# A change to a kernel

A Trainium2 kernel in raw Bass. Each change is traced through the code before it is run; then its result is given, and at the end why.

## The inputs

From the reference program:

~~~python
kernel_name = 'mk_flamingo_gated_d4_seqx_r8_a27d3c'
~~~

The reference program's inputs, by name, type and shape:

~~~text
x: float32 [32, 128, 128]
ctx_1024: float32 [32, 128, 128]
mask_BxSxS2_ff0: float32 [32, 128, 128]
mask_BxS2_ik0: int32 [32, 128]
g_xattn: float32 [4]
g_ffn: float32 [4]
L0_xattn_wq: float32 [128, 128]
L0_xattn_bq: float32 [128]
L0_xattn_wk: float32 [128, 128]
L0_xattn_bk: float32 [128]
L0_xattn_wv: float32 [128, 128]
L0_xattn_bv: float32 [128]
L0_xattn_wo: float32 [128, 128]
L0_xattn_bo: float32 [128]
L0_ffn_w1: float32 [512, 128]
L0_ffn_w2: float32 [128, 512]
L1_ffn_w_gate: float32 [512, 128]
L1_ffn_w_up: float32 [512, 128]
L1_ffn_w_down: float32 [128, 512]
L2_xattn_w_q: float32 [128, 128]
L2_xattn_w_kv: float32 [128, 16]
L2_xattn_w_concat: float32 [128, 128]
L2_ffn_switch_w: float32 [128, 8]
L2_ffn_switch_b: float32 [8]
L2_ffn_w1: float32 [8, 128, 512]
L2_ffn_b1: float32 [8, 512]
L2_ffn_w2: float32 [8, 512, 128]
L2_ffn_b2: float32 [8, 128]
L3_xattn_WQ: float32 [128, 128]
L3_xattn_WK: float32 [128, 128]
L3_xattn_WV: float32 [128, 128]
L3_xattn_WO: float32 [128, 128]
L3_ffn_W_exp: float32 [128, 512]
L3_ffn_b_exp: float32 [512]
L3_ffn_up_weights: float32 [9, 256, 2, 2]
L3_ffn_up_bias: float32 [512]
L3_ffn_down_weights: float32 [9, 256, 2, 2]
L3_ffn_W_con: float32 [512, 128]
L3_ffn_b_con: float32 [128]
L3_ffn_down_bias: float32 [128]
~~~

## The kernel

This version passes the check below. Parts that the changes do not touch are left out, as marked.

~~~python
from contextlib import ExitStack
import concourse.bass as bass
from concourse import mybir
ALU = mybir.AluOpType
ACT = mybir.ActivationFunctionType
AX = mybir.AxisListType
F32 = mybir.dt.float32
BF16 = mybir.dt.bfloat16
F16 = mybir.dt.float16
I32 = mybir.dt.int32
P = 128
NT = 32
NH, DH = 16, 8
NG, HG = 4, 4
NPART = 3
HR = 32
QT = 4
NQ = NT // QT
NP = NT // 2
HID = 512
NC = HID // P
NE = 8
NS = NT + NE
GC = 8
RW = P + 1
REGION = NT * P
ROWS = NE * REGION + NE * P
RING = 8
ROUTE_RING = 16
STAGES = 9
EPS = 1e-5
MAGIC = 1.5 * 2.0 ** 23
HALF_ZERO = 1536.0
TO_HALF = MAGIC + 0x6600
QMAX = 127.0
NEG = -1e9
SCORE_SCALE = DH ** -0.5
L1_SCALE = P ** -0.5
LOOP_FROM = 4
LAST_PHASE = "F3"
ORDER = ["L0", "F0", "L1", "F1", "L2", "F2", "L3", "F3"]
def gated_layers(nc, A, out, q_scratch, v_scratch, o_scratch, slot_in, slot_out):
    phases = ORDER[:ORDER.index(LAST_PHASE) + 1]
    ctx = ExitStack()
    with ctx:
        def sb(name, shape, dt=F32):
            return ctx.enter_context(nc.sbuf_tensor(name, shape, dt))
        def sem(name):
            return ctx.enter_context(nc.semaphore(name))
        bank_pair = [ctx.enter_context(nc.psum_tensor(f"bank{2 * i}{2 * i + 1}", [P, 2, 512], F32)) for i in range(4)]
        bank = [bank_pair[i // 2][:, i % 2, :] for i in range(8)]
# ... lines 52 to 137 left out
        VALS = 2 * QT
        VW = 32
# ... lines 140 to 144 left out
        ones_bf = sb("ones_bf", [P, P], BF16)
# ... lines 146 to 166 left out
        ranks = late[:, at + 96:at + 224].rearrange("p (b n t e) -> p b n t e", b=2, n=2, e=NE)
        starts = late[:, at + 224:at + 224 + (QT + 1) * NE].rearrange("p (t e) -> p t e", e=NE)
        dest = late[:, at + 264:at + 328].rearrange("p (b t e) -> p b t e", b=2, e=NE)
# ... lines 170 to 173 left out
        hot = sb("hot", [P, 2, QT, NE], BF16)
# ... lines 175 to 180 left out
        earlier = sb("earlier", [P, P], BF16)
# ... lines 182 to 194 left out
        expert_rows = nc.dram_tensor("expert_rows", (ROWS, RW), F32).ap()
        token_rows = nc.dram_tensor("token_rows", (1 + NT * P + NS * P, P), F32).ap()
# ... lines 197 to 212 left out
        def S(name):
            name = shared_name(name)[0]
            if name not in s:
                s[name] = sem(name)
            return s[name]
        def wait(eng, name, value):
            if not isinstance(value, int) or value > 0:
                eng.wait_ge(S(name), value + shared_name(name)[1])
                if not isinstance(value, int) and eng.engine in (nc.sync.engine, nc.gpsimd.engine):
                    eng.sem_inc(S("sp_passed" if eng.engine == nc.sync.engine else "pool_passed"), 1)
        def up_to(value, most):
            return min(value, most) if isinstance(value, int) else value
        def live(u, n=NT):
            return not isinstance(u, int) or 0 <= u < n
        def each_tile(eng, body, lead=1, tail=1, n=NT, loop_from=LOOP_FROM):
            for t in range(-lead, loop_from):
                body(t, t % 2)
            loop_to = n - max(2, 2 * ((lead + 1) // 2))
            with eng.Fori(loop_from, loop_to - 1, 2) as i:
                body(i, 0)
                body(i + 1, 1)
            for t in range(loop_to, n + tail):
                body(t, t % 2)
        def tile_of(buf, t):
            return buf[:, bass.ds(t * P, P)]
        def column(buf, t):
            return buf[:, bass.ds(t, 1)]
        def over_blocks(ap, n):
            return ap.unsqueeze(1).broadcast_to([ap.shape[0], n, ap.shape[1]])
        ATT = {"L0": dict(number=0, gate=0, lag=4), "L2": dict(number=1, gate=2, lag=2),
               "L3": dict(number=2, gate=3, lag=2)}
        LAST_ROUTED = NT - QT
        SPLIT_BY_POOL = ("L0", "L3")
        X_LEAD = 10
        NORMS = {"F0": 0, "L1": NT, "F1": 2 * NT, "L2": 3 * NT, "L3": 4 * NT, "F3": 5 * NT}
        SIZES_FROM, SCALES_IN, QUANTISED_FROM = 9, 15, 17
        TENSOR_BETWEEN = {12: range(-X_LEAD, -5), 13: (-5,), 14: (-4, -3)}
        SCALAR_BETWEEN = {11: range(-X_LEAD, -6), 12: (-6, -5), 13: (-4, -3)}
        R_XT, R_HOT, R_RANK, R_ROW = 7, 10, 11, 12
        PROJECT = 10
        CHUNKS = ((0, 1), (1, 3), (3, 5), (5, 8))
        def chunk_of(quad_no):
            return [first <= quad_no < last for first, last in CHUNKS].index(True)
        def iterations(layer):
            return range(-1 - PROJECT if layer == "L0" else -X_LEAD, NT + (R_ROW - QT + 1 if layer == "L2" else ATT[layer]["lag"]))
        def quad_done(t, after):
            return (t - after) // QT if (t - after) % QT == 0 and 0 <= (t - after) // QT < NQ else None
        def quad(t, lead):
            return (t + lead) // QT if (t + lead) % QT == 0 and 0 <= t + lead < NT else None
        def past(eng, name, n):
            if n > 0:
                eng.wait_ge(S(name), n)
        def xt_bank(layer, u):
            return bank[5 if layer == "F0" and u < 3 else 6]
        def bit_pairs(layer):
            return NP if layer == "F1" else 0
        def low_halves(ap):
            return ap.bitcast(F16).rearrange("p (f two) -> p two f", two=2)[:, 0, :]
        SET_IDENT, SET_VALS = 5, 9
        block = ctx.enter_context(nc.Block())
        @block.sync
        def _(sp):
            tok = "b s d -> s b d"
            def layer0_weight(i, name):
                sp.dma_start(l0_nat[:, i, :], A[name]).then_inc(S("w_l0"), 16)
            def chunk_load(c):
                first, last = CHUNKS[c]
                b, columns = slice(QT * first, QT * last), slice(QT * first * P, QT * last * P)
                sp.dma_start(x[:, columns].rearrange("p (b d) -> p b d", d=P),
                             A["x"][b].rearrange(tok)).then_inc(S(f"chunk_in{c}"), 16)
                if c == 0:
                    layer0_weight(2, "L0_xattn_wv")
                    layer0_weight(1, "L0_xattn_wk")
                    layer0_weight(3, "L0_xattn_wo")
                sp.dma_start(context[:, columns].rearrange("p (b d) -> p b d", d=P),
                             A["ctx_1024"][b].rearrange(tok)).then_inc(S(f"ctx_in_o_back{c}"), 16)
# ... lines 289 to 291 left out
            def row(name):
                return A[name].unsqueeze(0).broadcast_to([P, A[name].shape[0]])
            def later_weights():
                for n in range(2):
                    sp.wait_ge(S(f"q_out_slot_in{n}"), 16 * NQ // 2)
                sp.dma_start(l2_wq[:, :], A["L2_xattn_w_q"]).then_inc(S("w_att"), 16)
                for i in range(2):
# ... lines 299 to 378 left out
            if "F2" in phases:
# ... lines 380 to 385 left out
                for s_no in range(NS):
                    if s_no >= RING:
                        sp.wait_ge(S(f"G_back{s_no % 4}"), 16 * ((s_no - RING) // 4 + 1))
                    sp.wait_ge(S(f"q_out_slot_in{s_no % 2}"), 16 * (NQ // 2 + s_no // 2))
                    row = sp.value_load(row_int[0:1, s_no:s_no + 1], min_val=0, max_val=ROWS - P)
                    sp.dma_start(slot_x[:, s_no % RING, :], expert_rows[bass.ds(row, P), :]
# ... lines 392 to 403 left out
            def store(t, p):
                u = t - 1
                if live(u):
                    wait(sp, done, u + 1 + before)
                    sp.dma_start(out[bass.ds(u, 1)].rearrange("u s d -> (u s) d"),
                                 tile_of(x, u)).then_inc(S("stored"), 16)
# ... lines 410 to 412 left out
        def _(pool):
            n_set = 0
            def const(ins):
                nonlocal n_set
                n_set += 1
                ins.then_inc(S("pool_set"), 1)
            def settle():
                pool.wait_ge(S("pool_set"), n_set)
# ... lines 421 to 449 left out
            def link(ins, last=True):
                nonlocal n_link
                n_link += 1
                ins.then_inc(S("pool_link"), 1)
                if last:
                    pool.wait_ge(S("pool_link"), n_link)
# ... lines 456 to 469 left out
            def norms(stats_before, first, last, keep_scale=False):
                pool.wait_ge(S("stats"), stats_before + last)
                norm_of(first, last - first, keep_scale)
                pool.sem_inc(S("norms"), last - first)
# ... lines 474 to 477 left out
            pool.wait_ge(S("bo"), 1)
            pool.wait_ge(S("a_xn"), NQ)
            pool.tensor_tensor(x[:, :].rearrange("p (t d) -> p t d", d=P),
                               x[:, :].rearrange("p (t d) -> p t d", d=P), over_blocks(bo_row[:, :], NT),
                               ALU.add).then_inc(S("x_bo"), 1)
            def butterfly_weights(n):
                src = A["L3_ffn_up_weights"][n] if n < STAGES else A["L3_ffn_down_weights"][2 * STAGES - 1 - n]
                pool.dma_start(bf_w[:, n % 2, :],
                               src.rearrange("k i j -> (k i j)").unsqueeze(0).broadcast_to([P, 1024])
                               ).then_inc(S(f"bf_in{n % 2}"), 16)
# ... lines 488 to 493 left out
                def half(b, h):
                    if up:
                        return bf_up[:, b].rearrange("p m (n two s) -> p two m n s", two=2, s=w_n)[:, h]
                    return bf_dn[:, b].rearrange("p (n two s) -> p two n s", two=2, s=w_n)[:, h]
                def tmp(j):
                    if up:
                        return bf_t[:, j, :].rearrange("p (m n s) -> p m n s", m=2, s=w_n)
                    return bf_t[:, j, 0:HID // 2].rearrange("p (n s) -> p n s", s=w_n)
# ... lines 502 to 546 left out
            def quantised_weight(i, operation):
                own, inverse = quant_src[i], quant_inv[:, i:i + 1]
                if i == 0:
                    pool.wait_ge(S("wscale"), 1)
                if operation == 0:
                    link(pool.tensor_scalar(own, own, inverse, MAGIC, ALU.mult, ALU.add))
                elif operation == 1:
                    link(pool.tensor_scalar(own, own, -MAGIC, 1.0, ALU.add, ALU.mult))
                else:
                    pool.tensor_scalar(quant_bf0[:, i, :] if i < 2 else quant_bf[:, i - 2, :], own, 1.0, -1.0,
                                       ALU.min, ALU.max).then_inc(S("wq_ready"), 1)
# ... lines 558 to 593 left out
            if "F2" in phases:
                def norm_of_quad(c):
                    pool.wait_ge(S("stats"), NT * 5 + QT * (c + 1))
                    norm_of(QT * c, QT)
                    past(pool, f"scattered_{c % 4}", 16 * QT * (c // 4))
                    for w in range(QT * c, QT * c + QT):
                        pool.tensor_scalar(ring[:, w % ROUTE_RING, 0:P], tile_of(x, w), rstd[:, w:w + 1], shift[:, w:w + 1],
                                           ALU.mult, ALU.add).then_inc(S("R_xn"), 1)
                def rows_of_quad(c):
                    pool.wait_ge(S("R_cnt"), c + 1)
                    first = starts_0[:, :] if c == 0 else starts[:, QT, :]
                    link(pool.tensor_copy(starts[:, 0, :], first))
                    for j in range(QT):
                        link(pool.tensor_tensor(starts[:, j + 1, :], starts[:, j, :], ranks[:, c % 2, 1, j, :], ALU.add))
                    link(pool.tensor_tensor(dest[:, c % 2, :, :], ranks[:, c % 2, 0, :, :], starts[:, 0:QT, :], ALU.add))
                    link(pool.tensor_tensor(dest[:, c % 2, :, :], dest[:, c % 2, :, :], hot[:, c % 2, :, :], ALU.mult))
                    pool.sem_inc(S("R_start"), 1)
                def scatter(c):
                    if c == 0:
                        pool.wait_ge(S("zeroed"), 16 * NE)
                    first = c % 4 * QT
                    past(pool, f"scattered_{c % 4}", 16 * QT * (c // 4))
                    link(pool.iota(ring[:, first:first + QT, P:RW], [[P, QT], [1, 1]], base=1 + QT * P * c,
                                   channel_multiplier=1, allow_small_or_imprecise_dtypes=True))
                    pool.wait_ge(S("R_dest"), c + 1)
                    for t in range(QT * c, QT * c + QT):
                        pool.indirect_dma_start(
                            out=expert_rows, out_offset=bass.IndirectOffsetOnAxis(ap=dest_int[:, t:t + 1], axis=0),
                            in_=ring[:, t % ROUTE_RING, :], in_offset=None).then_inc(S(f"scattered_{c % 4}"), 16)
                for c in range(NQ + 1):
                    if c < NQ:
                        norm_of_quad(c)
                    if c >= 1:
                        rows_of_quad(c - 1)
                        scatter(c - 1)
                pool.iota(column_no, [[-HR, HG], [1, P]], base=0, channel_multiplier=0,
                          allow_small_or_imprecise_dtypes=True).then_inc(S("fut"), 1)
                for s_no in range(NS):
                    pool.wait_ge(S("G_yo"), s_no + 1)
                    pool.indirect_dma_start(
                        out=token_rows, out_offset=bass.IndirectOffsetOnAxis(
                            ap=slot_row_int[:, s_no:s_no + 1], axis=0),
                        in_=slot_y[:, s_no % 4, :], in_offset=None).then_inc(S(f"G_back{s_no % 4}"), 16)
            pool.wait_ge(S("wT_out"), 2)
            for first, last in ((0, 4), (4, 8), (8, 16), (16, NT)):
                norms(6 * NT, first, last, keep_scale=True)
            beside_last_attention()
        @block.scalar
        def _(act):
            def row(name):
                return A[name].unsqueeze(0).broadcast_to([P, A[name].shape[0]])
# ... lines 645 to 652 left out
            def project(c):
                n = c + 1
                if live(n, NQ):
                    act.wait_ge(S("a_norm"), chunk_of(n) + 1)
                    past(act, "a_xt", n - 1)
# ... lines 658 to 661 left out
                    m.then_inc(S("a_xn"), 1)
                if live(c, NQ):
                    act.wait_ge(S("a_xt"), c + 1)
                    past(act, "a_qp", 2 * (c - 1))
                    act.activation(xnT_ahead[:, c % 2, :], bank[c % 2], ACT.Copy).then_inc(S("a_xe"), 1)
                    if c < NQ // 2:
                        act.activation(contextT[:, QT * P * c:QT * P * (c + 1)], bank[2 + c % 2], ACT.Copy
                                       ).then_inc(S("a_ctxT"), 1)
            def quantised_layers_weight(i):
                name = ("L0_ffn_w1", "L0_ffn_w2", "L1_ffn_w_gate", "L1_ffn_w_up", "L1_ffn_w_down")[i]
                if i in (1, 4):
                    act.dma_start(quant_src[i], A[name]).then_inc(S("w_quant"), 16)
                else:
                    act.dma_start(quant_src[i].rearrange("p (c d) -> p c d", d=P),
                                 A[name].rearrange("(c p) d -> p c d", p=P)).then_inc(S("w_quant"), 16)
            def attention(layer):
                number, own, lag = ATT[layer]["number"], layer != "L0", ATT[layer]["lag"]
                tiles, quads = number * NT, number * NQ
                own_quads = quads - NQ
                if not own:
                    act.wait_ge(S("one_head"), 1)
                def quad_bank(c):
                    return bank[2] if own and c == 0 else bank[5]
                def exponentials(u, g):
                    act.wait_ge(S("t_s2"), 2 * (tiles + u) + g + 1)
                    past(act, "t_pv", 2 * (tiles + u - 1) + g + 1)
                    act.activation(probs[:, 2 * g:2 * g + 2, :, :].rearrange("k g i q -> k (g i q)"),
                                   bank_pair[1][:, :, :].rearrange("k g f -> k (g f)"),
                                   ACT.Exp).then_inc(S("t_ex"), 1)
                def one_head_keys(c, i):
                    if i == 0:
                        past(act, "t_s1", 2 * (tiles + QT * (c - 1)))
                        if layer == "L3" and c < 2:
                            act.wait_ge(S("B_res"), (c + 1) * NT // 2)
                        act.wait_ge(S("t_kn"), quads + c + 1)
                    act.activation(k_one[:, c % 2, i, :], k_all[:, c % 2, :], ACT.Copy, scale=one_head[:, i:i + 1]
                                   ).then_inc(S("t_k1"), 1)
                def one_head_queries(c, i):
                    past(act, "t_s2", 2 * (tiles + QT * (c - 1)))
                    act.wait_ge(S("t_qa"), quads + c + 1)
                    act.activation(q_one[:, c % 2, i, :], q_all[:, c % 2, :], ACT.Copy, scale=one_head[:, i:i + 1]
                                   ).then_inc(S("t_q23" if i >= 2 else "t_q01"), 1)
                def iteration(t):
                    c = quad(t, 5)
                    if c is not None:
                        past(act, "t_s1", 2 * (tiles + QT * (c - 1)))
                        act.wait_ge(S("t_qp" if own else "t_xt"), (own_quads if own else 0) + c + 1)
                        act.activation(q_all[:, c % 2, :], quad_bank(c), ACT.Copy, scale=SCORE_SCALE
                                       ).then_inc(S("t_qa"), 1)
                    c = quad(t, 4)
                    if own and c is not None:
                        past(act, "t_s2", 2 * (tiles + QT * (c - 1)))
                        act.wait_ge(S("t_kp"), quads + c + 1)
# ... lines 715 to 718 left out
                    c = quad(t, 2)
                    if own and c is not None:
                        act.wait_ge(S("t_vp"), own_quads + c + 1)
                        past(act, "t_pv", 2 * (tiles + QT * (c - 1)))
                        act.activation(vals[:, c % 2 * QT:c % 2 * QT + QT, :, 0:DH].rearrange("k j h d -> k (j h) d"),
                                       quad_bank(c).rearrange("k (f d) -> k f d", d=DH), ACT.Copy).then_inc(S("t_ve"), 1)
                    if own and quad(t, 4) is not None:
                        one_head_keys(quad(t, 4), 0)
                    if quad(t, 3) is not None and (own or t > -3):
                        one_head_keys(quad(t, 3), 2)
                    if live(t):
                        exponentials(t, 0)
                    if not own and quad(t, 4) is not None and t > -3:
                        one_head_keys(quad(t, 4), 0)
                    u = t - 1
# ... lines 734 to 750 left out
                    c = quad(t, 6)
                    if own and c is not None:
                        act.wait_ge(S("t_xt"), quads + c + 1)
                        past(act, "t_qp", own_quads + c)
                        act.activation(xnT_quad[:, :], quad_bank(c), ACT.Copy).then_inc(S("t_xe"), 1)
                    u = t + X_LEAD
                    if own and live(u):
                        past(act, "t_xt", quads + u // QT)
                        act.wait_ge(S("norms"), NORMS[layer] + u + 1)
                        act.activation(xn_quad[:, u % QT, :], x[:, u * P:(u + 1) * P], ACT.Identity,
                                       bias=shift[:, u:u + 1], scale=rstd[:, u:u + 1]).then_inc(S("t_xn"), 1)
                    if quad(t, 4) is not None and (own or t > -3):
                        one_head_keys(quad(t, 4), 1)
                    if quad(t, 3) is not None and (own or t > -3):
                        one_head_keys(quad(t, 3), 3)
                    if layer in SPLIT_BY_POOL and quad(t, 2) is not None:
                        one_head_queries(quad(t, 2), 0)
                    if quad(t, 2) is not None:
# ... lines 769 to 780 left out
            def run(layer):
                iteration = attention(layer)
                for t in iterations(layer):
                    iteration(t)
# ... lines 785 to 854 left out
            if "F2" in phases:
                act.wait_ge(S("R_hot"), NQ)
                act.activation(gate_exp, off_max, ACT.Exp).then_inc(S("R_exp"), 1)
                act.wait_ge(S("R_b1"), 1)
# ... lines 859 to 891 left out
        def _(pe):
            pe.wait_ge(S("pool_set"), SET_IDENT)
            def fill_wait(n, b=7):
                for _ in range(n):
                    pe.matmul(bank[b], ones_bf[:, :], over_blocks(ones_bf[:, :], HG), start=True, stop=True)
            pe.wait_ge(S("w_l0"), 64)
            for i in range(4):
                m = pe.transpose(bank[7][:, i * P:(i + 1) * P], l0_nat[:, i, :], ident[:, :])
            m.then_inc(S("wT"), 1)
            def project(c):
                n = c + 1
                if live(n, NQ):
                    pe.wait_ge(S("a_xn"), n + 1)
                    pe.wait_ge(S(f"ctx_in_o_back{chunk_of(n)}"), 16)
# ... lines 906 to 911 left out
                    m.then_inc(S("a_xt"), 1)
                if live(c, NQ):
                    pe.wait_ge(S("a_xe"), c + 1)
                    pe.wait_ge(S("a_ctxT"), c + 1)
# ... lines 916 to 930 left out
            def attention(layer):
                number, own = ATT[layer]["number"], layer != "L0"
                lag, masked = ATT[layer]["lag"], layer == "L3"
                tiles, quads = number * NT, number * NQ
                own_tiles, own_quads = tiles - NT, quads - NQ
                pe.wait_ge(S("pool_set"), SET_VALS)
                pe.wait_ge(S("fut"), 5)
# ... lines 938 to 944 left out
                def quad_bank(c):
                    return bank[2] if own and c == 0 else bank[5]
# ... lines 947 to 950 left out
                def group(buf, u, g):
                    at = slice(u % QT * P, u % QT * P + P)
                    rows = slice(HR * g, HR * g + HR)
                    return buf[rows, u // QT % 2, at] if len(buf.shape) == 3 else buf[rows, u // QT % 2, :, at]
                def pair_of_scores(u, g, v, f):
# ... lines 956 to 988 left out
                    if live(u):
                        pe.wait_ge(S("t_nm"), tiles + u + 1)
                        for s in range(2):
                            first = HR * (2 * g + s)
                            last = first + NPART * HG
                            m = pe.matmul(bank[2 + s], ones_bf[first:last, :], nmax_one[first:last, u % 2, :, :],
                                          start=False, stop=True)
                        m.then_inc(S("t_s2"), 1)
# ... lines 997 to 1000 left out
                    if g == 0:
                        past(pe, "t_ue", tiles + u)
                        if own:
                            pe.wait_ge(S("t_ve"), own_quads + u // QT + 1)
                        else:
                            pe.wait_ge(S(f"L0_v{u // QT % 2}"), 16 * (u // QT // 2 + 1))
                    v = vals[:, u % VALS, :, :].rearrange("k h c -> k (h c)")
                    for s in range(2):
                        for j in range(HG):
                            first = VW * (2 * HG * g + 2 * j + s) - VW // 2 * s
                            m = pe.matmul(bank[4][32 * j:32 * j + 32, g * P:(g + 1) * P], v[:, first:first + VW],
                                          probs[:, 2 * g + j // 2, j % 2 * 2 + s, :], start=(g == 0 and s == 0), stop=(g == 1 and s == 1))
                    m.then_inc(S("t_pv"), 1)
                def done(n):
                    return tiles + max(0, min(n, NT))
                def iteration(t):
                    u, w = t - lag, t - R_XT
                    routed = layer == "L2" and live(w, LAST_ROUTED)
                    last_routed = layer == "L2" and w == LAST_ROUTED
                    if layer == "L2" and t == -6:
                        pe.wait_ge(S("bit_ge"), 2 * 2 * NP)
                    if layer == "L2" and t == -3:
                        pe.wait_ge(S("bit_hm"), 2 * NP)
                    if layer == "L2" and t == 0:
                        pe.wait_ge(S("stats"), NT * 5)
                    if masked and t == -2:
                        pe.wait_ge(S("masks"), 1)
                    if not own and t == -2:
                        pe.wait_ge(S("a_qv"), 2 * NQ)
                    pair_of_scores(t, 0, t + 2, 1)
                    if live(t - 1):
# ... lines 1032 to 1034 left out
                    if layer == "L2":
                        past(pe, "R_lg", min(w, NT))
                        past(pe, "R_cnt", (t - R_RANK + QT - 1) // QT)
                    if live(u):
                        if own:
                            pe.wait_ge(S("t_on"), tiles + u + 1)
                        else:
                            pe.wait_ge(S(f"ctx_in_o_back{u % 4}"), 16 * (u // 4 + 2))
                        past(pe, "t_oe", tiles + u)
                        pe.transpose(bank[7][:, 0:P], o_tok[:, u % 2, :] if own else o_back[:, u % 4, :], ident[:, :]
                                     ).then_inc(S("t_ot"), 1)
                    if routed:
                        pe.wait_ge(S("R_xn"), w + 1)
                        past(pe, "t_oe", done(u))
                        pe.transpose(bank[7][:, 2 * P:3 * P], ring[:, w % ROUTE_RING, 0:P], ident[:, :]).then_inc(S("R_xt"), 1)
                    if last_routed:
                        pe.wait_ge(S("R_xn"), NT)
                        for j in range(QT):
                            m = pe.transpose(bank[0][:, j * P:(j + 1) * P], ring[:, (w + j) % ROUTE_RING, 0:P], ident[:, :])
                        m.then_inc(S("R_xt"), QT)
                    if live(t + 1):
                        pe.wait_ge(S("t_na"), 4 * (tiles + t + 2))
                        past(pe, "t_nm", tiles + t + 1)
                        past(pe, "t_on", done(t - 1))
                        past(pe, "t_res", done(u))
                        pe.transpose(bank[6][:, 3 * P:4 * P].bitcast(BF16)[:, 0:P], nmax_parts[:, (t + 1) % 2, :],
                                     ident_bf[:, :]).then_inc(S("t_mt"), 1)
                    c = quad(t, 6)
                    if c is not None:
                        if own:
                            pe.wait_ge(S("t_xn"), own_tiles + QT * (c + 1))
                            past(pe, "t_ve", own_quads + c)
# ... lines 1067 to 1075 left out
                    c = quad(t, 5)
                    if c is not None and (own or c > 0):
                        pe.wait_ge(S("t_qa"), quads + c + 1)
                        if own:
# ... lines 1080 to 1102 left out
                        pe.matmul(bank[7][:, P:P + 5], mean_mat[:, :], quant_sum[:, :], start=True, stop=True
                                  ).then_inc(S("wmean"), 1)
                    if live(t - 1):
                        pe.wait_ge(S("t_ue"), tiles + t)
                        for g in range(2):
                            m = pe.transpose(bank[6][:, g * P:(g + 1) * P],
                                             o_heads[:, (t - 1) % 2, g * P:(g + 1) * P], ident[:, :])
                        m.then_inc(S("t_ut"), 1)
                    if routed:
                        pe.wait_ge(S("R_xe"), w + 1)
                        past(pe, "t_oe", done(u + 1))
                        pe.matmul(bank[7][:, P:P + NE], xnT[:, w % 2, :], switch_w[:, :], start=True, stop=True
                                  ).then_inc(S("R_lp"), 1)
                    if last_routed:
                        pe.wait_ge(S("R_xe"), NT)
                        for j in range(QT):
                            m = pe.matmul(bank[7][:, P + j * NE:P + (j + 1) * NE], xnT_quad[:, j * P:(j + 1) * P],
                                          switch_w[:, :], start=True, stop=True)
                        m.then_inc(S("R_lp"), QT)
                    c = quad_done(t, R_RANK)
                    if layer == "L2" and c is not None:
                        pe.wait_ge(S("R_hot"), c + 1)
                        for n, counted in enumerate((earlier, ones_bf)):
                            m = pe.matmul(bank[7][:, P + (n + 1) * QT * NE:P + (n + 2) * QT * NE], counted[:, :],
                                          hot[:, c % 2, :, :].rearrange("k t e -> k (t e)"), start=True, stop=True)
                        m.then_inc(S("R_rank"), 1)
                    c = quad(t, 6)
                    if own and c is not None:
                        pe.wait_ge(S("t_xe"), own_quads + c + 1)
                        pe.matmul(quad_bank(c), wq, xnT_quad[:, :], start=True, stop=True).then_inc(S("t_qp"), 1)
                        if masked and c == 0:
                            fill_wait(3, 3)
                    c = quad(t, 3)
                    if own and c is not None:
                        pe.wait_ge(S("t_kn"), quads + c + 1)
                        for j in range(QT):
                            m = pe.matmul(quad_bank(c)[:, j * P:(j + 1) * P], tile_of(contextT, QT * c + j), wv,
                                          start=True, stop=True)
                        m.then_inc(S("t_vp"), 1)
                        if c == 0:
                            fill_wait(8, 3)
# ... lines 1144 to 1146 left out
            def run(layer):
                iteration = attention(layer)
                for t in iterations(layer):
                    iteration(t)
            def quantised_weights(layer, gated):
                for i in (0, 1, 2):
                    if i == 1 and not gated:
                        continue
                    n = {("F0", 0): 1, ("F0", 2): 2, ("F1", 0): 3, ("F1", 1): 4, ("F1", 2): 5}[layer, i]
                    pe.wait_ge(S("wq_ready"), n)
                    for c in range(NC):
                        m = pe.transpose(bank[i][:, :].bitcast(BF16)[:, c * P:(c + 1) * P],
                                         quant_bf[:, i, c * P:(c + 1) * P] if gated else
                                         quant_bf0[:, i // 2, c * P:(c + 1) * P], ident_bf[:, :])
                    m.then_inc(S("wqT"), 1)
                pe.wait_ge(S("wqT_out"), 2 if not gated else 5)
            def bit_ffn(layer, gated, steps, next_iteration=None):
                pairs = bit_pairs(layer)
                for j in steps:
# ... lines 1166 to 1197 left out
                    if live(v, NP):
# ... lines 1199 to 1206 left out
                        m.then_inc(S("bit_ht"), 1)
                    if next_iteration is not None and j in TENSOR_BETWEEN:
                        for t in TENSOR_BETWEEN[j]:
                            next_iteration(t)
# ... lines 1211 to 1247 left out
            if "F2" in phases:
# ... lines 1249 to 1253 left out
                m.then_inc(S("wT"), 1)
                pe.wait_ge(S("t_ve"), NQ)
                pe.wait_ge(S("w_moe"), 16 * 4)
                pe.transpose(bank[5][:, 0:NE * NC], moe_b1n[:, :], ident[0:NE * NC, 0:NE * NC]).then_inc(S("wT"), 1)
# ... lines 1258 to 1265 left out
                def load_expert(t):
                    if live(t, NS):
                        expert[t] = pe.value_load(expert_int[0:1, t:t + 1], min_val=0, max_val=NE - 1)
# ... lines 1269 to 1272 left out
                for t in range(-2, NS + 1):
                    if live(t + 2, NS):
                        pe.wait_ge(S(f"q_out_slot_in{t % 2}"), 16 * (NQ // 2 + (t + 2) // 2 + 1))
                        past(pe, "G_xe", t + 1)
                        pe.transpose(bank[(4, 7)[t % 2]][:, 0:P], slot_x[:, (t + 2) % RING, 0:P], ident[:, :]
# ... lines 1278 to 1339 left out
        def _(dve):
            n_link = 0
            def link(ins):
                nonlocal n_link
                n_link += 1
                ins.then_inc(S("dve_link"), 1)
                dve.wait_ge(S("dve_link"), n_link)
            n_step = 0
            def step(ins):
                nonlocal n_step
                n_step += 1
                ins.then_inc(S("bit_step"), 1)
                return n_step
            def tile_stats(u):
                if isinstance(u, int):
                    dve.bn_stats(stats[:, u, :], x[:, u * P:(u + 1) * P]).then_inc(S("stats"), 1)
                    return
                dve.bn_stats(stats[:, bass.ds(u, 1), :].rearrange("p u s -> p (u s)"), tile_of(x, u)
                             ).then_inc(S("stats"), 1)
            def normed(dst, u, name):
                wait(dve, "norms", NORMS[name.partition("_")[0]] + u + 1)
                dve.tensor_scalar(dst, tile_of(x, u), column(rstd, u), column(shift, u), ALU.mult,
                                  ALU.add).then_inc(S(name), 1)
# ... lines 1363 to 1375 left out
            def chunk_stats(c):
                dve.wait_ge(S(f"chunk_in{c}"), 16)
                for u in range(QT * CHUNKS[c][0], QT * CHUNKS[c][1]):
                    tile_stats(u)
# ... lines 1380 to 1383 left out
            def project(c):
                if c == -1:
                    chunk_stats(1)
                    chunk_stats(2)
                if live(c, NQ):
                    if c >= NQ // 2:
                        dve.wait_ge(S("a_xt"), c + 1)
                        dve.wait_ge(S("a_ctxT"), c)
                        dve.tensor_copy(contextT[:, QT * P * c:QT * P * (c + 1)], bank[2 + c % 2]
                                        ).then_inc(S("a_ctxT"), 1)
                    for n, (stage, own_bank, bias) in enumerate(((stage_q, bank[4], bq_row), (stage_v, bank[7], bv_row))):
                        dve.wait_ge(S("a_qp"), 2 * c + n + 1)
                        dve.tensor_tensor(stage[:, QT * c:QT * c + QT, :], own_bank.rearrange("p (j d) -> p j d", d=P),
# ... lines 1397 to 1403 left out
            def attention(layer, between=None):
                number, own = ATT[layer]["number"], layer != "L0"
                lag, gate = ATT[layer]["lag"], ATT[layer]["gate"]
                tiles, quads = number * NT, number * NQ
                def maxima(u, g):
                    order = 1 - g
                    dve.wait_ge(S("t_s1"), 2 * (tiles + u) + order + 1)
                    dve.tensor_reduce(nmax[:, u % 2, 0, :].rearrange("q (g i) -> q g i", i=HG)[:, 2 * g:2 * g + 2, :],
                                      bank_pair[0][:, :, :].rearrange("q g (i k) -> q g i k", i=HG), AX.X, ALU.max,
                                      negate=True).then_inc(S("t_mx"), 1)
                def one_head_queries(c, i):
                    if i == 0:
                        past(dve, "t_s2", 2 * (tiles + QT * (c - 1)))
                        dve.wait_ge(S("t_qa"), quads + c + 1)
                    dve.tensor_scalar(q_one[:, c % 2, i, :], q_all[:, c % 2, :], one_head[:, i:i + 1], None, ALU.mult
                                      ).then_inc(S("t_q01"), 1)
                def by_group(ap):
                    return ap.rearrange("q (g i) -> q g i", i=HG)
                for t in iterations(layer):
                    if between is not None and t > NT:
                        between(t - 1)
                    u, v, w = t - lag, t + 2, t - R_XT
# ... lines 1426 to 1433 left out
                    c = quad(t, 4)
                    if not own and c is not None and c > 0:
                        past(dve, "t_s2", 2 * (tiles + QT * (c - 1)))
                        dve.wait_ge(S("t_kp"), quads + c + 1)
# ... lines 1438 to 1440 left out
                    if live(t + 1):
                        dve.wait_ge(S("t_mt"), tiles + t + 2)
                        past(dve, "t_s2", 2 * (tiles + t))
                        dve.tensor_tensor(nmax_one[:, (t + 1) % 2, :, :], over_blocks(bank[6][:, 3 * P:4 * P].bitcast(BF16)[:, 0:P], HG),
                                          max_row[:, :].unsqueeze(2).broadcast_to([P, HG, P]), ALU.mult
                                          ).then_inc(S("t_nm"), 1)
                    if layer not in SPLIT_BY_POOL and quad(t, 2) is not None:
                        one_head_queries(quad(t, 2), 0)
                    if layer not in SPLIT_BY_POOL and quad(t, 1) is not None:
                        one_head_queries(quad(t, 1), 1)
                    if live(v):
# ... lines 1452 to 1481 left out
                        dve.wait_ge(S("t_na"), n_parts + 3)
                        dve.tensor_tensor(part[2], by_group(left), part[1], ALU.subtract).then_inc(S("t_na"), 1)
                    if live(u):
                        if not own:
                            dve.wait_ge(S("x_bo"), 1)
                        dve.wait_ge(S("t_yp"), tiles + u + 1)
                        dve.scalar_tensor_tensor(out=tile_of(x, u), in0=bank[6][:, 2 * P:3 * P],
                                                 scalar=tgate[:, gate:gate + 1], in1=tile_of(x, u),
                                                 op0=ALU.mult, op1=ALU.add).then_inc(S("t_res"), 1)
                    c = quad_done(t, R_RANK) if layer == "L2" else None
                    if c is not None:
                        dve.wait_ge(S("R_rank"), c + 1)
                        past(dve, "R_start", c - 1)
                        dve.tensor_copy(ranks[:, c % 2, :, :, :].rearrange("p n t e -> p (n t e)"),
                                        bank[7][:, P + QT * NE:P + 3 * QT * NE]).then_inc(S("R_cnt"), 1)
                    if layer == "L2" and w == LAST_ROUTED:
                        dve.wait_ge(S("R_lp"), NT)
                        dve.tensor_tensor(logits[:, w // QT % 2, :, :],
                                          bank[7][:, P:P + QT * NE].rearrange("p (t e) -> p t e", e=NE),
                                          over_blocks(switch_b[:, :], QT), ALU.add).then_inc(S("R_lg"), QT)
                    if layer == "L2" and live(w, LAST_ROUTED):
                        dve.wait_ge(S("R_lp"), w + 1)
                        dve.tensor_tensor(logits[:, w // QT % 2, w % QT, :], bank[7][:, P:P + NE], switch_b[:, :], ALU.add
                                          ).then_inc(S("R_lg"), 1)
                    if live(u):
                        dve.wait_ge(S("t_res"), tiles + u + 1)
                        tile_stats(u)
                    c = quad_done(t, R_HOT)
                    if layer == "L2" and c is not None:
                        hot_experts(c)
                    if layer == "L2" and t == NT + 2:
                        mask_rows()
                    c = quad_done(t, R_ROW)
                    if layer == "L2" and c is not None:
                        dve.wait_ge(S("R_start"), c + 1)
                        link(dve.tensor_reduce(quad_m, dest[:, c % 2, :, :], AX.X, ALU.add))
                        dve.tensor_copy(dest_int[:, QT * c:QT * c + QT], quad_m).then_inc(S("R_dest"), 1)
                    if not own:
                        project(t + PROJECT)
                    i = t - SIZES_FROM
                    if not own and 0 <= i < 5:
                        dve.wait_ge(S("w_quant"), 16 * 5)
                        link(dve.tensor_reduce(quant_sum[:, i:i + 1], quant_src[i], AX.X, ALU.add,
                                               apply_absolute_value=True))
                        if i == 4:
                            dve.sem_inc(S("wsum"), 1)
            def mask_rows():
                dve.wait_ge(S("t_s2"), 2 * 2 * NT)
                dve.wait_ge(S("keep_in"), 16)
                link(dve.tensor_copy(mask_f[:, 0:P], mask_nat[:, :]))
                dve.tensor_copy(mask_f[:, P:(1 + HG) * P].rearrange("t (b n j) -> t b n j", b=HG, j=HR),
                                mask_f[:, 0:P].rearrange("t (b j) -> t b j", j=HR).unsqueeze(2)
                                .broadcast_to([NT, HG, HG, HR])).then_inc(S("mask_f"), 1)
            def hot_experts(c):
                own, of_quad = logits[:, c % 2, :, :], off_max[:, QT * c:QT * c + QT, :]
                most = quad_m.unsqueeze(2).broadcast_to([P, QT, NE])
                numbers = over_blocks(expert_no[:, :], QT)
                dve.wait_ge(S("R_lg"), QT * (c + 1))
                past(dve, "R_dest", c)
                link(dve.tensor_reduce(quad_m, own, AX.X, ALU.max))
                link(dve.tensor_tensor(of_quad, own, most, ALU.subtract))
                link(dve.tensor_scalar(route_a, of_quad, 0.0, float(NE), ALU.is_lt, ALU.mult))
                link(dve.tensor_tensor(route_a, route_a, numbers, ALU.add))
                link(dve.tensor_reduce(quad_m, route_a, AX.X, ALU.min))
                past(dve, "R_start", c - 1)
                dve.tensor_tensor(hot[:, c % 2, :, :], numbers, most, ALU.is_equal).then_inc(S("R_hot"), 1)
            def quantised_weights(gated, gate):
                base = 0 if not gated else 2
                for k, i in enumerate((0, 1, 2) if gated else (0, 2)):
                    dve.wait_ge(S("wqT"), base + k + 1)
                    dve.tensor_copy(ffn_wT[:, i, :], bank[i][:, :].bitcast(BF16)[:, 0:HID]).then_inc(S("wqT_out"), 1)
                first, down, other = (2, 4, 3) if gated else (0, 1, 0)
                for col, i in enumerate((first, first, down, down, other)):
                    if i == down:
                        link(dve.tensor_scalar(ffn_sw[:, col:col + 1], quant_scale[:, i:i + 1], tgate[:, gate:gate + 1],
                                               None, ALU.mult))
                    else:
                        link(dve.tensor_copy(ffn_sw[:, col:col + 1], quant_scale[:, i:i + 1]))
# ... lines 1560 to 1623 left out
            def first_steps(t):
                if "F0" in phases:
                    if t == NT:
                        quantised_weights(False, 4)
                    bit_ffn("F0", False, range(t - NT - 4, t - NT - 3))
# ... lines 1629 to 1666 left out
            if "F2" in phases:
                dve.wait_ge(S("R_start"), NQ)
                link(dve.tensor_scalar(fill[:, 0, :], starts[:, QT, :], 1.0 / P, (P - 1) / P - 0.498, ALU.mult, ALU.add))
                link(dve.tensor_scalar(fill[:, 0, :], fill[:, 0, :], MAGIC, None, ALU.add))
# ... lines 1671 to 1749 left out
                def f3_weights():
                    dve.wait_ge(S("wT"), 6)
                    link(dve.tensor_copy(w_down[:, :, :].rearrange("p c d -> p (c d)"), bank[0]))
                    link(dve.tensor_copy(up_bias[:, :], bank[1][:, 0:NC]))
                    dve.sem_inc(S("f3_bias"), 1)
# ... lines 1755 to 1769 left out
def kernel(**inputs):
# ... lines 1771 to 1776 left out
    for name, a in inputs.items():
        a = _np.ascontiguousarray(a)
        arrays[f"in_{name}_dram"] = a
        args[name] = nc.dram_tensor(f"in_{name}_dram", a.shape, _mybir.dt.from_np(a.dtype), kind="ExternalInput").ap()
    out = nc.dram_tensor("out_0_dram", (NT, P, P), F32, kind="ExternalOutput").ap()
    slots = [nc.dram_tensor(f"slot_{n}", (NS * P, P), F32).ap() for n in ("in", "out")]
    scratch = [nc.dram_tensor(f"{n}_scratch", (NT, NH, P, DH), F32).ap() for n in "qvo"]
# ... lines 1784 to 1787 left out
~~~

## The check

Each version is built for the chip and then run in the instruction-level simulator with its race detector on. The run must end, and the outputs must be finite and agree with the reference within bounds. A version can fail by a data race, a semaphore race, a deadlock, NaN or inf, wrong values, a read of memory that it has not written, or a refusal by the build. The simulator fills memory that was never written with NaN and refuses most reads of bytes that still belong to an earlier tile.

## Change 1, to the kernel above

~~~diff
--- before.py
+++ after.py
@@ -623,8 +623,9 @@
                 for c in range(NQ + 1):
                     if c < NQ:
                         norm_of_quad(c)
+                    if 1 <= c < NQ - 1:
+                        rows_of_quad(c - 1)
                     if c >= 1:
-                        rows_of_quad(c - 1)
                         scatter(c - 1)
                 pool.iota(column_no, [[-HR, HG], [1, P]], base=0, channel_multiplier=0,
                           allow_small_or_imprecise_dtypes=True).then_inc(S("fut"), 1)
@@ -1013,6 +1014,12 @@
                     m.then_inc(S("t_pv"), 1)
                 def done(n):
                     return tiles + max(0, min(n, NT))
+                def ranks_of_quad(c):
+                    pe.wait_ge(S("R_hot"), c + 1)
+                    for n, counted in enumerate((earlier, ones_bf)):
+                        m = pe.matmul(bank[7][:, P + (n + 1) * QT * NE:P + (n + 2) * QT * NE], counted[:, :],
+                                      hot[:, c % 2, :, :].rearrange("k t e -> k (t e)"), start=True, stop=True)
+                    m.then_inc(S("R_rank"), 1)
                 def iteration(t):
                     u, w = t - lag, t - R_XT
                     routed = layer == "L2" and live(w, LAST_ROUTED)
@@ -1048,6 +1055,7 @@
                         past(pe, "t_oe", done(u))
                         pe.transpose(bank[7][:, 2 * P:3 * P], ring[:, w % ROUTE_RING, 0:P], ident[:, :]).then_inc(S("R_xt"), 1)
                     if last_routed:
+                        ranks_of_quad(NQ - 2)
                         pe.wait_ge(S("R_xn"), NT)
                         for j in range(QT):
                             m = pe.transpose(bank[0][:, j * P:(j + 1) * P], ring[:, (w + j) % ROUTE_RING, 0:P], ident[:, :])
@@ -1120,12 +1128,8 @@
                                           switch_w[:, :], start=True, stop=True)
                         m.then_inc(S("R_lp"), QT)
                     c = quad_done(t, R_RANK)
-                    if layer == "L2" and c is not None:
-                        pe.wait_ge(S("R_hot"), c + 1)
-                        for n, counted in enumerate((earlier, ones_bf)):
-                            m = pe.matmul(bank[7][:, P + (n + 1) * QT * NE:P + (n + 2) * QT * NE], counted[:, :],
-                                          hot[:, c % 2, :, :].rearrange("k t e -> k (t e)"), start=True, stop=True)
-                        m.then_inc(S("R_rank"), 1)
+                    if layer == "L2" and c is not None and c != NQ - 2:
+                        ranks_of_quad(c)
                     c = quad(t, 6)
                     if own and c is not None:
                         pe.wait_ge(S("t_xe"), own_quads + c + 1)
@@ -1494,6 +1498,8 @@
                         past(dve, "R_start", c - 1)
                         dve.tensor_copy(ranks[:, c % 2, :, :, :].rearrange("p n t e -> p (n t e)"),
                                         bank[7][:, P + QT * NE:P + 3 * QT * NE]).then_inc(S("R_cnt"), 1)
+                    if c is not None and c >= NQ - 2:
+                        last_rows(c)
                     if layer == "L2" and w == LAST_ROUTED:
                         dve.wait_ge(S("R_lp"), NT)
                         dve.tensor_tensor(logits[:, w // QT % 2, :, :],
@@ -1532,6 +1538,15 @@
                 dve.tensor_copy(mask_f[:, P:(1 + HG) * P].rearrange("t (b n j) -> t b n j", b=HG, j=HR),
                                 mask_f[:, 0:P].rearrange("t (b j) -> t b j", j=HR).unsqueeze(2)
                                 .broadcast_to([NT, HG, HG, HR])).then_inc(S("mask_f"), 1)
+            def last_rows(c):
+                dve.wait_ge(S("R_cnt"), c + 1)
+                dve.wait_ge(S("R_start"), c)
+                link(dve.tensor_copy(starts[:, 0, :], starts[:, QT, :]))
+                for j in range(QT):
+                    link(dve.tensor_tensor(starts[:, j + 1, :], starts[:, j, :], ranks[:, c % 2, 1, j, :], ALU.add))
+                link(dve.tensor_tensor(dest[:, c % 2, :, :], ranks[:, c % 2, 0, :, :], starts[:, 0:QT, :], ALU.add))
+                dve.tensor_tensor(dest[:, c % 2, :, :], dest[:, c % 2, :, :], hot[:, c % 2, :, :], ALU.mult
+                                  ).then_inc(S("R_start"), 1)
             def hot_experts(c):
                 own, of_quad = logits[:, c % 2, :, :], off_max[:, QT * c:QT * c + QT, :]
                 most = quad_m.unsqueeze(2).broadcast_to([P, QT, NE])
~~~

### Trace

1. The diff, in order.
   - Pool loop: `rows_of_quad(c - 1)` now runs only for `1 <= c < NQ - 1`. It touches starts, ranks, dest, hot and R_start.
   - PE: `ranks_of_quad(c)` takes over the old rank block (bank 7 columns 160 to 223, R_hot, R_rank).
   - PE: `if last_routed:` now begins with `ranks_of_quad(NQ - 2)`, ahead of the R_xn wait.
   - PE: the old site runs `ranks_of_quad(c)` only when `c != NQ - 2`.
   - DVE: `last_rows(c)` is called after the R_cnt copy for `c >= NQ - 2`.
   - DVE: `last_rows` is defined; it writes starts and dest, reads ranks and hot, and increments R_start.

2. Iteration numbers. NQ = 8 and QT = 4. `iterations("L2")` is range(-10, 41). Hot is at t = 10 + 4c, rank at 11 + 4c, row at 12 + 4c. For c = 6 these are 34, 35, 36; for c = 7 they are 38, 39, 40. `w = t - 7` equals LAST_ROUTED = 28 at t = 35. The moved rank block therefore stays in iteration 35 but runs earlier within it.

3. Are quads counted once? Pool covers c - 1 = 0..5 for c = 1..6. DVE covers 6 and 7. PE ranks 6 under `last_routed` and skips it at the old site, and ranks 7 at t = 39. R_start ends at 6 + 2 = 8, which `dve.wait_ge(S("R_start"), NQ)` needs. R_rank ends at 8. The counts close.

4. Can R_start values be met by the wrong increments? Pool gives values 1 to 6. `last_rows(6)` waits R_start >= 6 and only then gives 7. `last_rows(7)` waits >= 7 and gives 8. The two engines' increments are ordered by that first wait, so no semaphore race shows.

5. Who writes what `last_rows` reads? `starts[:, QT, :]` comes from Pool's rows 5, whose `link` waits precede `pool.sem_inc(S("R_start"), 1)`. ranks[0] comes from the copy that increments R_cnt, and `dve.wait_ge(S("R_cnt"), c + 1)` covers it. hot[0] for quad 6 is written on DVE with R_hot; R_cnt 7 follows R_rank 7, which follows PE's `pe.wait_ge(S("R_hot"), c + 1)`, so that chain covers it. Each later step is linked.

6. Overwrites. ranks[1] for c = 7 waits R_start >= 6, so Pool's rows 5 has read it. hot[1] at t = 38 also waits R_start >= 6. dest[0] was last read by DVE at row 4, whose reduction is linked. `scatter` uses dest_int and not dest or starts. The row block's own `dve.wait_ge(S("R_start"), c + 1)` covers the last dest write. All are SBUF operands on 128 partitions, so no operand rule is met.

7. Does anything deadlock? PE at t = 35 waits R_hot 7. DVE gives it at t = 34 after R_lg 28 and R_dest 6; R_dest 6 at t = 32 needs R_start 6, from Pool's rows 5, which needs R_cnt 6 from DVE at t = 31. Pool's norm_of_quad(7) follows scatter(5), which needs R_dest 6; then R_xn reaches 32. `last_rows(6)` needs only R_cnt 7 and R_start 6. scatter(6) needs R_dest 7 from t = 36, scatter(7) needs R_dest 8 from t = 40. No cycle appears in the printed lines.

8. Bank 7 before the moved matmuls. At t = 35 PE first passes `past(pe, "R_lg", min(w, NT))` = 28 and `past(pe, "R_cnt", ...)` with (35 - 11 + 3) // 4 = 6. At t = 34 the routed branch waited R_xe 28 and t_oe to its full count. Earlier printed readers of the bank are finished when `ranks_of_quad(6)` writes.

9. Bank 7 after them. Before the change PE wrote R_lp for the last quad, `bank[7][:, P + j * NE:...]`, and then the rank matmuls with R_rank. DVE's first read of the bank in that iteration waits on R_rank, so both writes were behind it: completion on PE is in program order, as the Trainium skill's TensorE page states. Now R_rank 7 fires first. DVE may then run `dve.tensor_copy(ranks[...], bank[7][:, P + QT * NE:P + 3 * QT * NE])`, a read of bank 7, while PE still has the R_lp matmuls to write into bank 7.

10. Question: does a wait hold those matmuls until the copy is done? PE's waits between the two are `pe.wait_ge(S("R_xn"), NT)` and `pe.wait_ge(S("R_xe"), NT)`, with other t = 35 blocks idle in the printed lines (t + 1, t - 1, c all out of range). R_xn 32 comes from Pool's norm_of_quad(7), which waits stats from t = 33 and scattered_3 of quad 3, neither behind R_cnt 7. R_xe follows R_xt, from the transposes into bank 0. The ACT lines that give R_xe are left out, and part of pair_of_scores and the PE iteration too; no printed line ties them to R_cnt. PE's next R_cnt wait, for 7, is at t = 36, after the R_lp matmuls.

11. Are disjoint columns enough? The read covers columns 160 to 223 and the write 128 to 159, on all partitions of the same bank. The Trainium skill's PSUM page says a TensorE write and a VectorE read in one bank and quadrant collide even at disjoint columns, and asks for a semaphore guard by bank. The passing lines guard by bank too, as `past(pe, "t_oe", done(u))` ahead of the transpose into columns 256 to 383.

12. The reverse side: DVE's R_lg read waits R_lp 32, after the writes, and PE next writes bank 7 for rank 7 after R_lg and R_cnt waits. That side closes. In time, the copy will usually end before the transposes, the ACT copy and R_xe have passed, so values would come out right; the order rests on timing alone.

13. Weighing: row arithmetic, counts, R_start and progress all close. The fault left is the unordered bank 7 pair at t = 35, DVE's quad 6 rank copy against PE's last R_lp matmuls. A race detector that follows semaphores should report it; an unseen wait in ACT's R_xe lines, or a detector that looks only at overlapping bytes or times, would let it through. The forecast is a data race on PSUM bank 7.

Verdict before the run: it fails with a data race (chance of passing: 32 in 100).

### Result

The version failed with a data race.

~~~text
PsumBankConflict: PSUM bank conflict (core 0): PE WRITE(bank67) and the earlier DVE READ(bank67) both use PSUM bank 7, partitions 0-31, and nothing orders them: the earlier instruction is DVE instruction #1408 and engine PE is only synchronized with DVE instructions through #1405.
Prior Instruction I-21583 : DVE TensorCopy wait:S[R_start]>=5 out=[dt.float32@late_set+2672:[[4096, 128], [1, 64]]] in=[dt.float32@bank67_set+672:[[1024, 128], [1, 64]]]  update:S[R_cnt]++1
Current Instruction I-13270 :  PE Matmult wait:S[R_xe]>=32 out=[dt.float32@bank67_set+640:[[1024, 128], [1, 8]]] in=[dt.float32@switch_w_set:[[8, 128], [1, 8]], dt.float32@xnT_quad_set:[[512, 128], [1, 128]]] start_tensor_calc=True stop_tensor_calc=True tile_size=(128, 128) tile_position=(0, 0) 
Prior Instruction Traceback:
  File
~~~

## Trying a fix

Steps 9 to 11 found this. DVE #1408 is the quad 6 `ranks` copy, reading from offset 672, column 160; the PE Matmult at 640, column 128, waits only `R_xe` >= 32, and PE knows DVE through #1405. It needs `R_cnt` >= 7 first.

~~~diff
--- before.py
+++ after.py
@@ -1124,4 +1124,5 @@
                     if last_routed:
                         pe.wait_ge(S("R_xe"), NT)
+                        pe.wait_ge(S("R_cnt"), NQ - 1)
                         for j in range(QT):
                             m = pe.matmul(bank[7][:, P + j * NE:P + (j + 1) * NE], xnT_quad[:, j * P:(j + 1) * P],
~~~

`R_cnt` 7 comes from the copy itself, so all four matmuls follow its read. The copy needs `R_rank` 7 and `R_start` 5, both available before this wait, so printed lines show no cycle. `R_cnt` 8 needs `R_rank` 8, issued after the wait, so the count is safe. Quad 7 already has its `R_cnt` wait at t = 40. The remaining risk is a left-out wait or reader of `starts` that counted on Pool's order. Chance of passing: 88 in 100.

The patched version passed the check.

The run bears out the cause. The one-line patch cures the fault: all four logits matmuls now wait for DVE's quad 6 copy, and nothing of the change is undone. It gives up the freedom of these matmuls, and of the PE work queued behind them, to overlap that copy. The forecast's worry about a left-out wait or reader of `starts` did not come true in this run. The printed lines show no second place to mend; the patched version was not run on a chip.

## Why change 1 failed

In the passing kernel both PE writes preceded R_rank, so the copy's wait on R_rank stood behind both.

The deciding rule comes from the message and the Trainium skill's PSUM page: two engines in one bank and quadrant collide even at disjoint columns. By that page a chip does not arbitrate; an overlap in time raises an error and mostly corrupts the read. Whether this pair would overlap is not run.

The trace in hindsight. The forecast was right: a data race on PSUM bank 7.

Step 9 decided it, and steps 10 and 11 completed it. Their recounts hold: the next R_cnt wait of 7 at t = 36, columns 160 to 223 and 128 to 159.

Step 10 rested on left-out ACT, pair_of_scores and PE lines. The message settles that doubt, since it finds nothing that orders the pair. It also settles step 13's doubt about the detector, which follows ordering by bank. Step 12's "values would come out right" is not run. Step 7's finding of no cycle agrees with the patched version, which ran to its end with one more wait on PE.

To carry over. When a PE write and its semaphore increment are moved ahead of another PE write to the same PSUM bank and quadrant, check which read or write on another engine that increment now releases early, and whether the later PE write is ordered after its completion, even at disjoint columns.
